# A change to a kernel

A Trainium2 kernel in raw Bass. Each change is traced through the code before it is run; then its result is given, and at the end why.

## The inputs

From the reference program:

~~~python
kernel_name = 'mk_conv_preact_d2_conv_nchw32_r2_8fecf5'
~~~

The reference program's inputs, by name, type and shape:

~~~text
x: float32 [8, 32, 192, 192]
L0_conv_w_off: float32 [64, 32, 3, 3]
L0_conv_b_off: float32 [64]
L0_conv_w_dcn: float32 [32, 32, 3, 3]
L0_conv_b_dcn: float32 [32]
L1_conv_w1: float32 [32, 64]
L1_conv_b1: float32 [64]
L1_conv_w2: float32 [64, 288]
L1_conv_b2: float32 [288]
~~~

## The kernel

This version passes the check below. Parts that the changes do not touch are left out, as marked.

~~~python
from contextlib import ExitStack
import numpy as np
import concourse.bass as bass
from concourse import mybir
F32 = mybir.dt.float32
BF16 = mybir.dt.bfloat16
U16 = mybir.dt.uint16
ALU = mybir.AluOpType
ACT = mybir.ActivationFunctionType
P = 128
C = 32
G = P // C
B, H, W = 8, 192, 192
HW = H * W
WP = W + 2
NB = 4
CHUNKS = H // (G * NB)
TOTAL = B * CHUNKS
HALF = NB // 2
N = NB * W
BLOCKS = H // G
HID = 64
EPS = 1e-5
CNT = HW // G
STILES = 8
SW = HW // G // STILES
XS, SS, YS, HS = 3, 3, 17, 4
ABOVE, MID, BELOW = 0, 1, 2
BANK = 512
Q = 2
CQ = C // Q
PAIRS = W // 2
PW = PAIRS + 2
OW = PAIRS + 1
DCN_STEP = 3
DW_STEP = 19
LAST = TOTAL - 1
TAIL = TOTAL - DW_STEP
TAPS = Q * 2 * 2 * 2
K_AVG, K_EYE, K_CEN = slice(0, P), slice(P, P + CQ), slice(P + CQ, P + CQ + TAPS)
K_SIGN = slice(P + CQ + TAPS, P + CQ + TAPS + 1)
K_ALL = P + CQ + TAPS + 1
SUMS, M_REL, M_SQ, V_ALL, V_EPS = slice(0, 2), *(slice(i, i + 1) for i in range(2, 6))
C_XM, C_OB, C_DB, C_YM, C_HID, C_TAP, C_WB = 0, 2, 4, 6, 8, 9, 9 + TAPS
BANDS = [(g, o) for o in range(2) for g in range(G) if 0 <= g - o <= 2]
LOADED, LOADED_LATE = 16 * 6, 16 * 5
X_STEPS, Y_STEPS = 7, 11
LERPS = 7
PADDED = 4
def x_dmas(n):
    return 3 + (n % CHUNKS in (0, CHUNKS - 1))
def s_dmas(n):
    return 2 + (n % CHUNKS % SS == 0) + 2 * (n % CHUNKS == CHUNKS - 1)
def r_dmas(n):
    return 1
def h_dmas(n):
    return 3 if n % CHUNKS == CHUNKS - 1 or n % YS == YS - 1 else 2
def ring(n, slots, dmas):
    return 16 * sum(dmas(m) for m in range(n % slots, n + 1, slots))
EDGES = 4
STAGED = -(-STILES * SW // (Q * PW))
def y_rows(b):
    return sum(2 + (CHUNKS * m % YS > (CHUNKS * m + CHUNKS - 1) % YS) for m in range(b))
def pads_set(n):
    b, j = divmod(n, CHUNKS)
    return PADDED * b + (min(j, 2) + 1 if j < CHUNKS - 1 else PADDED)
def split_cols(first):
    at = first // 2 if first % 2 else PAIRS + first // 2
    return slice(at, at + PAIRS)
def small_order():
    order = [("xm", 0), ("ob", 0)]
    for b in range(B + 1):
        if b:
            order += [("ym", b - 1), ("hid", b - 1), ("tap", b - 1), ("wb", b - 1)]
        if b + 1 < B:
            order += [("xm", b + 1), ("ob", b + 1)]
    return {key: i for i, key in enumerate(order)}
SMALL = small_order()
def block_kernel(nc, x, planes, w_off, b_off, w_dcn, b_dcn, w1, b1, w2, b2, consts, xr, w_edge, pivots, w1x, out):
    with ExitStack() as ctx:
        def sb(name, shape, dt=F32):
            return ctx.enter_context(nc.sbuf_tensor(name, shape, dt))
        def sem(name):
            return ctx.enter_context(nc.semaphore(name))
        xv = [sb(f"xv{s}", [P, 3, NB, WP]) for s in range(XS)]
        nb = [sb(f"nb{s}", [P, 3, NB, W]) for s in range(2)]
        du = [sb(f"du{s}", [P, NB, W]) for s in range(2)]
        dv = [sb(f"dv{s}", [P, NB, W]) for s in range(2)]
        mu = [sb(f"mu{s}", [P, NB, W], BF16) for s in range(2)]
        mv = [sb(f"mv{s}", [P, NB, W], BF16) for s in range(2)]
        sr = sb("sr", [P, SS * NB, WP])
        sh = sb("sh", [P, SS * NB, WP])
        yr = sb("yr", [P, YS * NB, Q, PW])
        yh = sb("yh", [P, HS * NB, Q, PW])
        yf = sb("yf", [P, 2, Q, PW])
        ypad = [sb(f"ypad{s}", [P, Q, PW]) for s in range(2)]
        ot = [sb(f"ot{s}", [P, NB, Q, OW]) for s in range(2)]
        st = [sb(f"st{s}", [P, SW]) for s in range(2)]
        junk = sb("junk", [P, N], BF16)
        wo = sb("wo", [P, 2, 3, 2 * C])
        wo_sum = sb("wo_sum", [P, 2, 2 * C])
        wd_sum = sb("wd_sum", [P, Q, C])
        mr = [sb(f"mr{s}", [P, 1]) for s in range(2)]
        wos = [sb(f"wos{s}", [P, 2, 3, 2 * C]) for s in range(2)]
        wd = sb("wd", [P, 3, Q, C])
        wds = [sb(f"wds{s}", [P, 3, Q, C]) for s in range(2)]
        wdc = sb("wdc", [P, 3, Q, C])
        wde = sb("wde", [P, 3, Q, C])
        rxs = sb("rxs", [P, 1])
        se = sb("se", [P, 2, WP])
        fe = sb("fe", [P, 2, WP])
        wy = [sb(f"wy{s}", [P, Q, 2, 2 * C]) for s in range(2)]
        w1r = sb("w1r", [P, Q, P])
        w2r = sb("w2r", [P, TAPS // 2, P])
        b2r = sb("b2r", [P, TAPS])
        b1c = sb("b1c", [P, 1])
# ... lines 117 to 119 left out
        zero = sb("zero", [P, 2 * WP])
# ... lines 121 to 126 left out
        half = sb("half", [P, 1])
# ... lines 128 to 149 left out
        z = ctx.enter_context(nc.psum_tensor("z", [P, 2, 2, BANK], F32))
        dc = ctx.enter_context(nc.psum_tensor("dc", [P, Q, BANK], F32))
        dw = ctx.enter_context(nc.psum_tensor("dw", [P, BANK], F32))
        sm = ctx.enter_context(nc.psum_tensor("sm", [P, BANK], F32))
# ... lines 154 to 159 left out
        x_in = [sem(f"x_in{s}") for s in range(XS)]
# ... lines 161 to 167 left out
        e_in = [sem(f"e_in{s}") for s in range(2)]
        o_out = [sem(f"o_out{s}") for s in range(2)]
        piv = sem("piv")
        centred = sem("centred")
        bo_half = sem("bo_half")
        st_used = sem("st_used")
        x_row = sem("x_row")
        y_row = sem("y_row")
        pads = sem("pads")
        s_pads = sem("s_pads")
        h_pads = sem("h_pads")
        off_mm = sem("off_mm")
        z_read = sem("z_read")
        mirror = sem("mirror")
        sided = sem("sided")
        prepped = sem("prepped")
        lerp = sem("lerp")
        x_free = sem("x_free")
        sampled = sem("sampled")
        dcn_mm = sem("dcn_mm")
        y_done = sem("y_done")
        y_sq = sem("y_sq")
        dw_mm = sem("dw_mm")
        o_done = sem("o_done")
        small = sem("small")
# ... lines 193 to 197 left out
        wo_ok = sem("wo_ok")
        wd_ok = sem("wd_ok")
        we_ok = sem("we_ok")
        w_sums = sem("w_sums")
# ... lines 202 to 204 left out
        lines = x.rearrange("b h c w -> b (h c) w")
        def blocks_of(b, first, count):
            return lines[b, first:first + P * count, :].rearrange("(k p) w -> p k w", p=P)
        def wait(eng, s, value):
            if value > 0:
                eng.wait_ge(s, value)
        def first_tile(t, i):
            return t[:].rearrange("p k q w -> p (k q w)")[:, SW * i:SW * (i + 1)]
        def s_at(n):
            return n % SS * NB
        def y_at(n):
            return n % YS * NB
        def h_at(n):
            return n % HS * NB
        def late(n):
            if n == LAST:
                spare = nb[0][:].rearrange("p v k w -> p (v k w)")[:, 0:NB * Q * PW]
                return spare.rearrange("p (k q w) -> p k q w", q=Q, w=PW)
            return yh[:, h_at(n):h_at(n) + NB]
        def dw_bank(c, q):
            return z[:, (c - TAIL) % 2, q, 0:NB * OW] if c >= TAIL else dw[:, 0:NB * OW]
        @block.sync
        def _(sp):
            def x_load(n):
                b, j = divmod(n, CHUNKS)
                k = j * NB
                wait(sp, x_free, n - XS + 1)
                v, done = xv[n % XS], x_in[n % XS]
                for view in range(3):
                    line, k0, k1 = P * k + C * (view - 1), 0, NB
                    if j == 0 and view == ABOVE:
                        sp.dma_start(v[C:P, view, 0, 1:W + 1], lines[b, 0:P - C, :]).then_inc(done, 16)
                        k0 = 1
                    if j == CHUNKS - 1 and view == BELOW:
                        sp.dma_start(v[0:P - C, view, NB - 1, 1:W + 1],
                                     lines[b, H * C - P + C:H * C, :]).then_inc(done, 16)
                        k1 = NB - 1
                    sp.dma_start(v[:, view, k0:k1, 1:W + 1],
                                 blocks_of(b, line + P * k0, k1 - k0)).then_inc(done, 16)
            def st_load(b, i):
                wait(sp, st_used, b * STILES + i - 1)
                if b == 1 and i == 0:
                    sp.wait_ge(first_sum, STILES)
                sp.dma_start(st[i % 2][:], planes[b, i]).then_inc(st_in[i % 2], 16)
            def s_shift(n):
                b, j = divmod(n, CHUNKS)
                k, done = s_at(n), s_sh[n % SS]
                sp.wait_ge(sampled, n + 1)
                sp.wait_ge(s_pads, SS * b + min(j + 1, SS))
                wait(sp, dcn_mm, 2 * (n - 2))
                lo, hi = slice(0, P // 2), slice(P // 2, P)
                sp.dma_start(sh[lo, k:k + NB, :], sr[hi, k:k + NB, :]).then_inc(done, 16)
                if j == 0:
                    sp.dma_start(se[hi, b % 2, :], sr[lo, k, :]).then_inc(se_in[b % 2], 16)
                    sp.dma_start(fe[2 * C:3 * C, b % 2, :], sr[0:C, k, :]).then_inc(done, 16)
                    sp.dma_start(sh[hi, k:k + NB - 1, :], sr[lo, k + 1:k + NB, :]).then_inc(done, 16)
                elif k == 0:
                    sp.dma_start(sh[hi, SS * NB - 1, :], sr[lo, 0, :]).then_inc(done, 16)
                    sp.dma_start(sh[hi, 0:NB - 1, :], sr[lo, 1:NB, :]).then_inc(done, 16)
                else:
                    sp.dma_start(sh[hi, k - 1:k + NB - 1, :], sr[lo, k:k + NB, :]).then_inc(done, 16)
                if j == CHUNKS - 1:
                    sp.wait_ge(se_in[b % 2], 16 * (b // 2 + 1))
                    sp.dma_start(sh[hi, k + NB - 1, :], se[hi, b % 2, :]).then_inc(done, 16)
                    sp.dma_start(fe[C:2 * C, b % 2, :], sr[P - C:P, k + NB - 1, :]).then_inc(done, 16)
            def y_shift(n):
                b, j = divmod(n, CHUNKS)
                k, to, done = y_at(n), late(n), y_end if n == LAST else y_sh[n % HS]
                lo, hi = slice(0, P // 2), slice(P // 2, P)
                if j == 0:
                    sp.wait_ge(y_row, y_rows(b + 1))
                    wait(sp, e_in[b % 2], EDGES * 16 * (b // 2))
                    sp.dma_start(yf[hi, b % 2], yr[lo, k]).then_inc(f_in[b % 2], 16)
                if n != LAST:
                    wait(sp, dw_mm, Q * (n - HS + 1))
                sp.dma_start(to[lo], yr[hi, k:k + NB]).then_inc(done, 16)
                if j == CHUNKS - 1:
                    sp.wait_ge(f_in[b % 2], 16 * (b // 2 + 1))
                    sp.dma_start(to[hi, 0:NB - 1], yr[lo, k + 1:k + NB]).then_inc(done, 16)
                    sp.dma_start(to[hi, NB - 1], yf[hi, b % 2]).then_inc(done, 16)
                elif n % YS == YS - 1:
                    sp.dma_start(to[hi, 0:NB - 1], yr[lo, k + 1:k + NB]).then_inc(done, 16)
                    sp.dma_start(to[hi, NB - 1], yr[lo, 0]).then_inc(done, 16)
                else:
                    sp.dma_start(to[hi], yr[lo, k + 1:k + NB + 1]).then_inc(done, 16)
            def store(n):
                b, j = divmod(n, CHUNKS)
                sp.wait_ge(o_done, 2 * (n + 1))
                sp.dma_start(out[b, :, NB * j:NB * j + NB], ot[n % 2][:]).then_inc(o_out[n % 2], 16)
# ... lines 294 to 321 left out
            y_shift(LAST)
            for n in range(TOTAL - CHUNKS + 1, LAST):
                y_shift(n)
                store(n - 3)
            for n in range(LAST - 3, TOTAL):
                store(n)
            for s in range(2):
                sp.wait_ge(o_out[s], 16 * TOTAL // 2)
        @block.tensor
        def _(pe):
            halves = (slice(0, 2 * C), slice(2 * C, P))
            quarters = [slice(C * g, C * g + C) for g in range(G)]
            def conv(acc, weights, whole, moved):
                for kx in range(3):
                    for m, view in zip(halves, (whole, moved)):
                        last = nc.tensor.matmul(acc[m], weights[:, kx, :], view[:, :, kx:kx + W],
                                                start=kx == 0, stop=kx == 2)
                return last
            def offsets(n, i):
                b, j = divmod(n, CHUNKS)
                v = xv[n % XS]
                if i == 0:
                    pe.wait_ge(x_in[n % XS], ring(n, XS, x_dmas))
                    pe.wait_ge(pads, pads_set(n))
                    if j == 0:
                        pe.wait_ge(wo_ok, b + 1)
                wait(pe, z_read, 2 * (n - 1) + i + 1)
                for h in range(2):
                    k = slice(HALF * h, HALF * h + HALF)
                    last = conv(z[:, i, h, 0:HALF * W], wos[b % 2][:, i], v[:, ABOVE, k, :], v[:, BELOW, k, :])
                last.then_inc(off_mm, 1)
            def deform(n, q):
                b, j = divmod(n, CHUNKS)
                k = s_at(n)
                if q == 0:
                    if j == 0:
                        pe.wait_ge(wd_ok, b + 1)
                    pe.wait_ge(s_sh[n % SS], ring(n, SS, s_dmas))
                    if j < CHUNKS - 1:
                        pe.wait_ge(s_sh[(n + 1) % SS], ring(n + 1, SS, s_dmas))
                    else:
                        pe.wait_ge(h_pads, 2 * b + 2)
                        pe.wait_ge(we_ok, b + 1)
                wait(pe, y_done, Q * (n - 1) + q + 1)
                weights = wds[b % 2]
                whole, moved = sr[:, k:k + NB], sh[:, k:k + NB]
                for kx in range(3):
                    for r, view in enumerate((whole, moved)):
                        for h in range(2):
                            m = slice(C * (2 * r + h), C * (2 * r + h) + C)
                            cols = split_cols(kx + h)
                            first, final = kx == 0, kx == 2
                            final = final and (r == 0 or j < CHUNKS - 1)
                            last = nc.tensor.matmul(dc[m, q, 0:NB * PAIRS], weights[:, kx, q], view[:, :, cols],
                                                    start=first, stop=final)
                if j == CHUNKS - 1:
                    n3 = (NB - 1) * PAIRS
                    for kx in range(3):
                        for h in range(2):
                            m = slice(C * (2 + h), C * (2 + h) + C)
                            last = nc.tensor.matmul(dc[m, q, n3:n3 + PAIRS], wde[:, kx, q],
                                                    fe[:, b % 2, split_cols(kx + h)], start=False, stop=kx == 2)
                last.then_inc(dcn_mm, 1)
            def depthwise(n, q):
                b, j = divmod(n, CHUNKS)
                if q == 0:
                    if j == 0:
                        pe.wait_ge(wy_ok, b + 1)
                    if n == LAST:
                        pe.wait_ge(y_end, 16 * h_dmas(n))
                    else:
                        pe.wait_ge(y_sh[n % HS], ring(n, HS, h_dmas))
                    if j == CHUNKS - 1:
                        pe.wait_ge(e_in[b % 2], 16 * EDGES * (b // 2 + 1))
                if n < TAIL:
                    wait(pe, o_done, Q * n + q)
                elif n < TAIL + 2:
                    pe.wait_ge(z_read, 2 * LAST + n - TAIL + 1)
                else:
                    pe.wait_ge(o_done, Q * (n - 2) + q + 1)
                acc, k = dw_bank(n, q), y_at(n)
                for t in range(2):
                    for m, view in zip(halves, (yr[:, k:k + NB, q], late(n)[:, :, q])):
                        last = nc.tensor.matmul(acc[m], wy[b % 2][:, q, t], view[:, :, t:t + OW],
                                                start=t == 0, stop=t == 1)
                last.then_inc(dw_mm, 1)
            def small_turn(what, b):
                wait(pe, small_rd, SMALL[what, b])
            def average(what, b, col, src):
                small_turn(what, b)
                for m in quarters:
                    last = nc.tensor.matmul(sm[m, col:col + src.shape[1]], kc[:, K_AVG][:, m], src, start=True, stop=True)
                last.then_inc(small, 1)
            def x_mean(b):
                pe.wait_ge(x_tot, b + 1)
                average("xm", b, C_XM, xn[:, SUMS])
            def idle_products(count):
                for _ in range(count):
                    nc.tensor.matmul(z[:, 0, 0, 0:HALF * W], zero[:, 0:P], zero[:, 0:HALF * W], start=True, stop=True)
            def x_biases(b):
                pe.wait_ge(mr_ok, 2 * b + 1)
                small_turn("ob", b)
                mean = mr[b % 2][:]
                for i in range(2):
                    for g, m in enumerate(quarters):
                        half = slice(C * (g % 2), C * (g % 2) + C)
                        nc.tensor.matmul(sm[m, C_OB + i:C_OB + i + 1], wo_sum[:, i, half], mean, start=True, stop=True)
                for q in range(Q):
                    for m in quarters:
                        last = nc.tensor.matmul(sm[m, C_DB + q:C_DB + q + 1], wd_sum[:, q], mean,
                                                start=True, stop=True)
                last.then_inc(small, 1)
            def y_means(b):
                pe.wait_ge(y_tot, b + 1)
                average("ym", b, C_YM, yn[:, 0:2])
            def hidden(b):
                pe.wait_ge(y_step, Y_STEPS * b + 8)
                if b == 0:
                    pe.wait_ge(loaded_late, LOADED_LATE)
                small_turn("hid", b)
                for m in quarters:
                    for q in range(Q):
                        nc.tensor.matmul(sm[m, C_HID:C_HID + 1], w1r[:, q, m], pooled[:, q:q + 1],
                                         start=q == 0, stop=False)
                    last = nc.tensor.matmul(sm[m, C_HID:C_HID + 1], w1xr[:, m], pooled_x[:], start=False, stop=True)
                last.then_inc(small, 1)
            def taps(b):
                small_turn("tap", b)
                for t in range(TAPS // 2):
                    for m in quarters:
                        last = nc.tensor.matmul(sm[m, C_TAP + t:C_TAP + TAPS:TAPS // 2], w2r[:, t, m], hid[:],
                                                start=True, stop=True)
                last.then_inc(small, 1)
            def y_bias(b):
                pe.wait_ge(wy_ok, b + 1)
                small_turn("wb", b)
                for q in range(Q):
                    for t in range(2):
                        for g, m in enumerate(quarters):
                            half = slice(C * (g % 2), C * (g % 2) + C)
                            last = nc.tensor.matmul(sm[m, C_WB + q:C_WB + q + 1], wy[b % 2][:, q, t, half], my_neg[:],
                                                    start=t == 0, stop=t == 1)
                last.then_inc(small, 1)
            pe.wait_ge(cleared, 5)
            pe.wait_ge(first_in[STILES - 3], 16)
            idle_products(4)
            pe.wait_ge(loaded, LOADED)
            x_mean(0)
            idle_products(2)
            x_biases(0)
            for i in range(TOTAL):
                b, o = divmod(i, CHUNKS)
                c, d = i - DW_STEP, i - DCN_STEP
                if b and o == 7:
                    y_bias(b - 1)
                if c >= 0:
                    depthwise(c, 0)
                offsets(i, 0)
                offsets(i, 1)
                if c >= 0:
                    depthwise(c, 1)
                if d >= 0:
                    deform(d, 0)
                if b and o == 5:
                    taps(b - 1)
                if d >= 0:
                    deform(d, 1)
                if b and o == 3:
                    y_means(b - 1)
                if b and o == 4:
                    hidden(b - 1)
# ... lines 493 to 497 left out
            def depthwise_both(n):
                for q in range(Q):
                    depthwise(n, q)
            def deform_both(n):
                for q in range(Q):
                    deform(n, q)
# ... lines 504 to 520 left out
        def _(act):
            def offset(n, i):
                b, j = divmod(n, CHUNKS)
                s = n % 2
                d = (du, dv)[i][s]
                act.wait_ge(off_mm, 2 * n + i + 1)
                wait(act, sampled, n - 1)
                nc.scalar.activation(d[:].rearrange("p (h k) w -> p h (k w)", h=2),
                                     z[:, i, :, 0:HALF * W], ACT.Tanh, bias=ob[b % 2][:, i:i + 1], scale=0.5)\
                    .then_inc(z_read, 1)
                act.wait_ge(z_read, 2 * n + i + 1)
            def side(n, i):
                s = n % 2
                nc.scalar.activation((mu, mv)[i][s][:], (du, dv)[i][s][:], ACT.Relu, scale=-1.0)\
                    .then_inc(prepped, 1)
                if i == 1 and n % CHUNKS in (0, CHUNKS - 1):
                    mirror_row(n)
            def size(n, i):
                d = (du, dv)[i][n % 2]
                nc.scalar.activation(d[:], d[:], ACT.Abs, scale=0.5).then_inc(prepped, 1)
            def sides(n):
                s, v = n % 2, xv[n % XS]
                act.wait_ge(x_in[n % XS], ring(n, XS, x_dmas))
                act.wait_ge(pads, pads_set(n))
                wait(act, sampled, n - 1)
                nc.scalar.activation(nb[s][:, :, :, 1:W], v[:, :, :, 1:W], ACT.Copy)
                nc.scalar.activation(nb[s][:, :, :, 0:1], v[:, :, :, 2:3], ACT.Copy).then_inc(sided, 1)
            def mirror_row(n):
                top = n % CHUNKS == 0
                q, k = (slice(0, C), 0) if top else (slice(P - C, P), NB - 1)
                act.wait_ge(prepped, 4 * n + 3)
                kw = dict(func=ACT.Identity, bias=half[q]) if top else dict(func=ACT.Copy)
                nc.scalar.activation(out=mv[n % 2][q, k, :], in_=zero[q, 0:W], **kw).then_inc(mirror, 1)
            def finish(n, h):
                act.wait_ge(dw_mm, 2 * n + h + 1)
                if h == 0:
                    wait(act, o_out[n % 2], 16 * (n // 2))
                nc.scalar.activation(ot[n % 2][:, :, h], dw_bank(n, h).rearrange("p (k w) -> p k w", w=OW),
                                     ACT.Identity, bias=wb[:, h:h + 1]).then_inc(o_done, 1)
            def x_sums(b, i):
                s = i % 2
                act.wait_ge(st_in[s], (b - 1) * (16 * STILES // 2) + 16 * (i // 2 + 1))
                nc.scalar.activation(st[s][:], st[s][:], ACT.Identity, bias=npiv[:, b:b + 1],
                                     accum_out=xs1[:, i:i + 1]).then_inc(centred, 1)
                act.wait_ge(centred, (b - 1) * STILES + i + 1)
                nc.scalar.activation(st[s][:], st[s][:], ACT.Square,
                                     accum_out=xs2[:, i:i + 1]).then_inc(st_used, 1)
# ... lines 568 to 579 left out
            def y_square(n):
                b, j = divmod(n, CHUNKS)
                k = y_at(n)
                act.wait_ge(r_in[n % YS], ring(n, YS, r_dmas))
                wait(act, y_sq, n)
                nc.scalar.activation(junk[:].rearrange("p (k q w) -> p k q w", q=Q, w=PAIRS),
                                     yr[:, k:k + NB, :, 1:PAIRS + 1], ACT.Square, bias=nmx[b % 2][:], accum_out=ys2[b % 2][:, j:j + 1])\
                    .then_inc(y_sq, 1)
            def totals(first, second, to_first, to_second, signal):
                nc.scalar.activation(first, first, ACT.Identity, scale=1.0 / CNT, accum_out=to_first)
                nc.scalar.activation(second, second, ACT.Identity, scale=1.0 / CNT,
                                     accum_out=to_second).then_inc(signal, 1)
            def x_totals(b):
                act.wait_ge(st_used, (b + 1) * STILES)
                totals(xs1[:], xs2[:], xn[:, 0:1], xn[:, 1:2], x_tot)
            def y_totals(b):
                act.wait_ge(y_sq, (b + 1) * CHUNKS)
                sums = ys1[b % 2]
                nc.scalar.activation(yj[:, 0:Q], sums[:], ACT.Identity, scale=1.0 / CNT, accum_out=yn[:, 0:1])
                for q in range(Q):
                    nc.scalar.activation(yj[:, Q + q], sums[:, q], ACT.Identity, scale=Q / CNT,
                                         accum_out=ymq[:, q:q + 1])
                nc.scalar.activation(ys2[b % 2][:], ys2[b % 2][:], ACT.Identity, scale=1.0 / CNT,
                                     accum_out=yn[:, 1:2]).then_inc(y_tot, 1)
            def read(what, b, dst, src, func=ACT.Identity, **kw):
                act.wait_ge(small, SMALL[what, b] + 1)
                nc.scalar.activation(dst, src, func, **kw).then_inc(small_rd, 1)
            def hidden_read(b):
                act.wait_ge(small, SMALL["hid", b] + 1)
                for half_of, m in enumerate((slice(0, HID), slice(HID, P))):
                    last = nc.scalar.activation(hid[m, half_of:half_of + 1], sm[m, C_HID:C_HID + 1], ACT.Relu,
                                                bias=b1c[m], scale=1.0 / (2 * G))
                last.then_inc(small_rd, 1)
# ... lines 613 to 676 left out
            def finish_both(n):
                for q in range(Q):
                    finish(n, q)
# ... lines 680 to 704 left out
        def _(dve):
            def select(n):
# ... lines 707 to 709 left out
                dve.wait_ge(sided, n + 1)
                dve.wait_ge(prepped, 4 * n + 1)
                m3 = mu[s][:].bitcast(U16).unsqueeze(1).to_broadcast([P, 3, NB, W])
                nc.vector.copy_predicated(q[:, :, :, 1:W - 1], m3[:, :, :, 1:W - 1],
                                          v[:, :, :, 3:W + 1]).then_inc(lerp, 1)
                m1 = mv[s][:].bitcast(U16)
                dve.wait_ge(prepped, 4 * n + 3)
                if j in (0, CHUNKS - 1):
                    dve.wait_ge(mirror, 2 * b + 1 + (j > 0))
                dve.wait_ge(lerp, at + 1)
                nc.vector.copy_predicated(v[:, ABOVE, :, 1:W + 1], m1, v[:, BELOW, :, 1:W + 1]).then_inc(lerp, 1)
                nc.vector.copy_predicated(q[:, ABOVE], m1, q[:, BELOW]).then_inc(lerp, 1)
            def blend(n):
                s, v, q, k = n % 2, xv[n % XS], nb[n % 2], s_at(n)
                at = n * LERPS
                two, own = q[:, ABOVE:MID + 1], v[:, ABOVE:MID + 1, :, 1:W + 1]
                u2 = du[s][:].unsqueeze(1).to_broadcast([P, 2, NB, W])
                dve.wait_ge(lerp, at + 3)
                nc.vector.tensor_tensor(two, two, own, ALU.subtract).then_inc(lerp, 1)
                dve.wait_ge(lerp, at + 4)
                dve.wait_ge(prepped, 4 * n + 4)
                nc.vector.tensor_tensor(two, two, u2, ALU.mult).then_inc(lerp, 1)
                dve.wait_ge(lerp, at + 5)
                nc.vector.tensor_tensor(two, two, own, ALU.add).then_inc(x_free, 1)
                dve.wait_ge(x_free, n + 1)
                nc.vector.tensor_tensor(q[:, ABOVE], q[:, ABOVE], q[:, MID], ALU.subtract).then_inc(lerp, 1)
                dve.wait_ge(lerp, at + 6)
                nc.vector.tensor_tensor(q[:, ABOVE], q[:, ABOVE], dv[s][:], ALU.mult).then_inc(lerp, 1)
                wait(dve, dcn_mm, 2 * (n - 2))
                if n >= SS:
                    dve.wait_ge(s_sh[n % SS], ring(n - SS, SS, s_dmas))
                dve.wait_ge(lerp, at + 7)
                by_parity = sr[:, k:k + NB].rearrange("p k (e w) -> p k e w", e=2)[:, :, :, 0:PAIRS]
                side, own = (q[:, view].rearrange("p k (w e) -> p k e w", e=2) for view in (ABOVE, MID))
                nc.vector.tensor_tensor(by_parity, side, own, ALU.add).then_inc(sampled, 1)
            dve.wait_ge(cleared, 5)
            dve.wait_ge(piv, 1)
            for i in range(STILES):
                dve.wait_ge(first_in[i], 16)
                wait(dve, first_sum, i)
                nc.vector.scalar_tensor_tensor(
                    out=st[0][:], in0=first_tile(yr, i), scalar=npiv[:, 0:1],
                    in1=zero[:, 0:1].to_broadcast([P, SW]), op0=ALU.add, op1=ALU.add,
                    accum_out=xs1[:, i:i + 1]).then_inc(first_sum, 1)
            dve.wait_ge(x_step, 2)
            top, v, m = slice(0, C), xv[0], mx[0]
            nc.vector.tensor_scalar(v[top, ABOVE, 0, 1:W + 1], zero[top, 0:W], m[top], None, ALU.add)\
                .then_inc(x_row, 1)
            dve.wait_ge(x_row, 1)
            for view in (ABOVE, BELOW):
                last = nc.vector.tensor_scalar(v[:, view, :, 0:WP:WP - 1],
                                               zero[:, 0:2 * NB].rearrange("p (k e) -> p k e", e=2), m[:], None,
                                               ALU.add)
            last.then_inc(pads, 1)
            dve.wait_ge(loaded, LOADED)
            dve.wait_ge(x_step, X_STEPS)
            nc.vector.tensor_scalar(wos[0][:], wo[:], rx[:], None, ALU.mult).then_inc(wo_ok, 1)
            for i in range(TOTAL):
                select(i)
                blend(i)
        @block.gpsimd
        def _(pool):
            ts, tt = nc.gpsimd.tensor_scalar, nc.gpsimd.tensor_tensor
            def x_norm(b):
                at = b * X_STEPS
                mean = mvx[:, 0:1]
                pool.wait_ge(small_rd, SMALL["xm", b] + 1)
                tt(mx[b % 2][:], mean, npiv[:, b:b + 1], ALU.subtract).then_inc(x_step, 1)
                tt(nmx[b % 2][:], npiv[:, b:b + 1], mean, ALU.subtract).then_inc(x_step, 1)
                tt(xn[:, M_SQ], mean, mean, ALU.mult).then_inc(x_step, 1)
                pool.wait_ge(x_step, at + 3)
                tt(xn[:, V_ALL], mvx[:, 1:2], xn[:, M_SQ], ALU.subtract).then_inc(x_step, 1)
                pool.wait_ge(x_step, at + 4)
                ts(xn[:, V_EPS], xn[:, V_ALL], EPS, None, ALU.add).then_inc(x_step, 1)
                pool.wait_ge(x_step, at + 5)
                tt(rx[:], xn[:, V_EPS], half[:], ALU.pow).then_inc(x_step, 1)
                tt(xdev[b % 2][:], xn[:, 0:1], mean, ALU.subtract).then_inc(x_step, 1)
                pool.wait_ge(x_step, at + 7)
            def x_weights(b):
                tt(mr[b % 2][:], nmx[b % 2][:], rx[:], ALU.mult).then_inc(mr_ok, 1)
                tt(rxs[:], kc[:, K_SIGN], rx[:], ALU.mult).then_inc(mr_ok, 1)
                if b >= 2:
                    pool.wait_ge(off_mm, 2 * CHUNKS * (b - 1))
                if b:
                    ts(wos[b % 2][:], wo[:], rx[:], None, ALU.mult).then_inc(wo_ok, 1)
                if b >= 2:
                    pool.wait_ge(dcn_mm, 2 * CHUNKS * (b - 1))
                ts(wds[b % 2][:], wd[:], rx[:], None, ALU.mult).then_inc(wd_ok, 1)
            def edge_weights(b):
                wait(pool, dcn_mm, Q * CHUNKS * b)
                pool.wait_ge(mr_ok, 2 * b + 2)
                ts(wde[:], wdc[:], rxs[:], None, ALU.mult).then_inc(we_ok, 1)
                pool.wait_ge(we_ok, b + 1)
            def set_pads(n):
                b, j = divmod(n, CHUNKS)
                v, m = xv[n % XS], mx[b % 2]
                wait(pool, off_mm, 2 * (n - XS + 1))
                if j in (0, CHUNKS - 1):
                    wait(pool, x_free, n - XS + 1)
                    if j > 0 and b + 1 < B:
                        pool.wait_ge(x_step, X_STEPS * (b + 2))
                    elif j > 0:
                        pool.wait_ge(wy_ok, b)
                    q, view, k = (slice(0, C), ABOVE, 0) if j == 0 else (slice(P - C, P), BELOW, NB - 1)
                    ts(v[q, view, k, 1:W + 1], zero[q, 0:W], m[q], None, ALU.add).then_inc(x_row, 1)
                    pool.wait_ge(x_row, 2 * b + (1 if j == 0 else 2))
                if j == CHUNKS - 1:
                    pool.sem_inc(pads, 1)
                    return
                for view in (ABOVE, BELOW):
                    last = ts(v[:, view, :, 0:WP:WP - 1],
                              zero[:, 0:2 * NB].rearrange("p (k e) -> p k e", e=2), m[:], None, ALU.add)
                last.then_inc(pads, 1)
            def set_s_pads(n):
                b = n // CHUNKS
                k = s_at(n)
                wait(pool, dcn_mm, 2 * (n - SS + 1))
                ts(sr[:, k:k + NB, PAIRS:WP:OW], zero[:, 0:2 * NB].rearrange("p (k e) -> p k e", e=2),
                   mx[b % 2][:], None, ALU.add).then_inc(s_pads, 1)
            def set_edges(b):
                if b >= 2:
                    pool.wait_ge(dcn_mm, Q * CHUNKS * (b - 1))
                pool.wait_ge(pads, pads_set(CHUNKS * b + 2))
                for at, q in enumerate((slice(0, C), slice(P - C, P))):
                    ts(fe[q, b % 2, :], zero[q, 0:WP], mx[b % 2][q], None, ALU.add).then_inc(h_pads, 1)
                    pool.wait_ge(h_pads, 2 * b + at + 1)
            def y_norm(b):
                at = b * Y_STEPS
                pool.wait_ge(small_rd, SMALL["ym", b] + 1)
                tt(my[:], mvy[:, 0:1], mx[b % 2][:], ALU.add).then_inc(y_step, 1)
                tt(yn[:, M_SQ], mvy[:, 0:1], mvy[:, 0:1], ALU.mult).then_inc(y_step, 1)
                pool.wait_ge(y_step, at + 2)
                tt(yn[:, V_ALL], mvy[:, 1:2], yn[:, M_SQ], ALU.subtract).then_inc(y_step, 1)
                pool.wait_ge(y_step, at + 3)
                ts(yn[:, V_EPS], yn[:, V_ALL], EPS, None, ALU.add).then_inc(y_step, 1)
                pool.wait_ge(y_step, at + 4)
                tt(ry[:], yn[:, V_EPS], half[:], ALU.pow).then_inc(y_step, 1)
                tt(pooled[:], ymq[:], mvy[:, 0:1].to_broadcast([P, Q]), ALU.subtract).then_inc(y_step, 1)
                pool.wait_ge(y_step, at + 6)
                ts(pooled[:], pooled[:], ry[:], None, ALU.mult).then_inc(y_step, 1)
                ts(pooled_x[:], xdev[b % 2][:], ry[:], float(Q), ALU.mult, ALU.mult).then_inc(y_step, 1)
                ts(my_neg[:], my[:], -1.0, None, ALU.mult)
            def set_y_pads(b):
                first, last = CHUNKS * b, CHUNKS * b + CHUNKS - 1
                runs = [(y_at(first), y_at(last) + NB)]
                if y_at(last) < y_at(first):
                    runs = [(y_at(first), YS * NB), (0, y_at(last) + NB)]
                for k0, k1 in runs:
                    ts(yr[:, k0:k1, :, 0:PW:PW - 1].rearrange("p k q e -> p (k q) e"),
                       zero[:, 0:2 * Q * (k1 - k0)].rearrange("p (k e) -> p k e", e=2),
                       my[:], None, ALU.add).then_inc(y_row, 1)
                wait(pool, e_in[b % 2], 16 * EDGES * (b // 2))
                ts(ypad[b % 2][:].rearrange("p q w -> p (q w)"), zero[:, 0:Q * PW], my[:], None,
                   ALU.add).then_inc(y_row, 1)
            def set_y_edges(b):
                n = CHUNKS * b + CHUNKS - 1
# ... lines 866 to 869 left out
                else:
                    pool.wait_ge(y_sh[n % HS], ring(n, HS, h_dmas))
                for p0 in (P - 3 * CQ, P - CQ):
                    pool.dma_start(yr[p0:p0 + CQ, k], ypad[b % 2][p0:p0 + CQ]).then_inc(e_in[b % 2], 16)
                for p0 in (0, C):
                    pool.dma_start(to[p0:p0 + CQ, NB - 1], ypad[b % 2][p0:p0 + CQ]).then_inc(e_in[b % 2], 16)
            def y_weights(b):
                at = b * Y_STEPS
                pool.wait_ge(small_rd, SMALL["tap", b] + 1)
                tt(tap[:], tapr[:], b2r[:], ALU.add).then_inc(y_step, 1)
                pool.wait_ge(y_step, at + 9)
                ts(tap[:], tap[:], ry[:], None, ALU.mult).then_inc(y_step, 1)
                pool.wait_ge(y_step, at + 10)
                tt(tap[:], tap[:], kc[:, K_CEN], ALU.add).then_inc(y_step, 1)
                pool.wait_ge(y_step, at + 11)
                if b >= 2:
                    pool.wait_ge(dw_mm, 2 * CHUNKS * (b - 1))
# ... lines 887 to 889 left out
            def add_residual(n):
                b, j = divmod(n, CHUNKS)
                k = y_at(n)
                pool.wait_ge(y_done, Q * (n + 1))
                pool.dma_start(yr[:, k:k + NB], xr[b, j], accum_op=ALU.add).then_inc(r_in[n % YS], 16)
            nc.gpsimd.memset(zero[:], 0.0).then_inc(cleared, 1)
            nc.gpsimd.memset(half[:], -0.5).then_inc(cleared, 1)
            nc.gpsimd.memset(hid[:], 0.0).then_inc(cleared, 1)
            nc.gpsimd.memset(yr[:].rearrange("p k q w -> p (k q w)")[:, STILES * SW:STAGED * Q * PW], 0.0).then_inc(cleared, 1)
            nc.gpsimd.memset(yr[:, STAGED:, :, 0:PW:PW - 1].rearrange("p k q e -> p (k q) e"), 0.0).then_inc(cleared, 1)
            for t, a in ((kc, consts), (wo, w_off), (bo, b_off), (wd, w_dcn), (bd, b_dcn), (wdc, w_edge)):
                pool.dma_start(t[:], a).then_inc(loaded, 16)
            pool.wait_ge(pv_in, 16)
            ts(npiv[:], pv[:], -1.0, None, ALU.mult).then_inc(piv, 1)
            pool.wait_ge(cleared, 5)
            pool.wait_ge(loaded, LOADED)
            tt(wo_sum[:], wo[:, :, 0], wo[:, :, 1], ALU.add).then_inc(w_sums, 1)
            tt(wd_sum[:], wd[:, 0], wd[:, 1], ALU.add).then_inc(w_sums, 1)
            pool.wait_ge(w_sums, 2)
            tt(wo_sum[:], wo_sum[:], wo[:, :, 2], ALU.add).then_inc(w_sums, 1)
            tt(wd_sum[:], wd_sum[:], wd[:, 2], ALU.add).then_inc(w_sums, 1)
            pool.wait_ge(w_sums, 4)
            x_norm(0)
            x_weights(0)
            pool.wait_ge(pads, 1)
            for i in range(TOTAL):
                b, o = divmod(i, CHUNKS)
                if i > DCN_STEP:
                    add_residual(i - DCN_STEP - 1)
                if o == 0:
                    if b == 0:
                        set_pads(i + 1)
# ... lines 922 to 953 left out
def finish_out(got):
    got = np.asarray(got).reshape(B, 2, 2, 2, CQ, BLOCKS, Q, OW)
    image = np.empty((B, CQ, Q, BLOCKS, 2, 2, PAIRS, 2), got.dtype)
    for h in range(2):
        image[..., h] = got[:, :, 1 - h, ..., h:h + PAIRS].transpose(0, 3, 5, 4, 1, 2, 6)
    return np.roll(image.reshape(B, C, H, W), 2, axis=2)
def kernel(x, L0_conv_w_off, L0_conv_b_off, L0_conv_w_dcn, L0_conv_b_dcn, L1_conv_w1, L1_conv_b1,
# ... lines 961 to 966 left out
    order = np.arange(C).reshape(CQ, Q).T.reshape(C)
# ... lines 968 to 971 left out
    asc = np.ascontiguousarray
    def bands(taps):
        full = np.zeros((G, *taps.shape[1:-1], 2, C), taps.dtype)
        for g, o in BANDS:
            full[g, ..., o, :] = taps[g - o]
        return full.reshape(P, *taps.shape[2:-1], 2 * C)
# ... lines 978 to 981 left out
    for at, (q, t, h, o) in enumerate(np.ndindex(Q, 2, 2, 2)):
        ky, kx = 2 * pr + po - o, 2 * t + ph - h
        on = (ky >= 0) & (ky <= 2) & (kx >= 0) & (kx <= 2)
# ... lines 985 to 988 left out
    xc = asc(np.asarray(x)[:, order])
    w_dcn = bands(asc(L0_conv_w_dcn)[order][:, order].transpose(2, 1, 3, 0))
    w_edge = np.zeros((G, C, 3, Q, 2, CQ), np.float32)
    by_row = w_dcn.reshape(G, C, 3, 2, Q, CQ)
    w_edge[2, ..., 0, :] = w_edge[3, ..., 0, :] = by_row[2, ..., 0, :, :]
    w_edge[1, ..., 1, :] = w_edge[0, ..., 1, :] = by_row[1, ..., 1, :, :]
    rows = np.roll(np.asarray(x), -1, axis=2).reshape(B, CQ, Q, CHUNKS, NB, 2, 2, PAIRS, 2)
    xr = np.zeros((B, CHUNKS, 2, 2, 2, CQ, NB, Q, PW), np.float32)
    xr[..., 1:PAIRS + 1] = rows.transpose(0, 3, 5, 8, 6, 1, 4, 2, 7)
    arrays = {
        "x": asc(xc.transpose(0, 2, 1, 3)),
        "planes": asc(xc.reshape(B, C, G, STILES, SW).transpose(0, 3, 2, 1, 4)).reshape(B, STILES, P, SW),
        "w_off": bands(asc(L0_conv_w_off).reshape(C, 2, C, 3, 3)[order][:, :, order].transpose(3, 2, 1, 4, 0)),
        "b_off": asc(np.tile(asc(L0_conv_b_off).reshape(C, 2)[order], (G, 1))),
        "w_dcn": asc(w_dcn.reshape(P, 3, 2, Q, CQ).transpose(0, 1, 3, 2, 4)).reshape(P, 3, Q, C),
        "b_dcn": asc(asc(L0_conv_b_dcn).reshape(CQ, Q)[pc]),
        "w1": asc(np.tile(asc(L1_conv_w1).reshape(CQ, Q, HID)[pc], (1, 1, 2))),
        "b1": asc(np.tile(asc(L1_conv_b1), 2)).reshape(P, 1),
        "w2": w2.reshape(P, TAPS // 2, P),
        "b2": b2,
        "consts": consts,
        "xr": xr.reshape(B, CHUNKS, P, NB, Q, PW),
        "w_edge": w_edge.reshape(P, 3, Q, C),
        "pivots": asc(np.tile(np.asarray(x)[:, ::Q, 0, 0].T, (P // CQ, 1))),
        "w1x": asc(np.tile(asc(L1_conv_w1).reshape(CQ, Q, HID)[pc, po], (1, 2))),
# ... lines 1014 to 1016 left out
    args = [nc.dram_tensor(name, a.shape, mybir.dt.from_np(a.dtype), kind="ExternalInput").ap()
            for name, a in maps.items()]
    out = nc.dram_tensor("out", (B, P, BLOCKS, Q, OW), F32, kind="ExternalOutput").ap()
# ... lines 1020 to 1023 left out
~~~

## The check

Each version is built for the chip and then run in the instruction-level simulator with its race detector on. The run must end, and the outputs must be finite and agree with the reference within bounds. A version can fail by a data race, a semaphore race, a deadlock, NaN or inf, wrong values, a read of memory that it has not written, or a refusal by the build. The simulator fills memory that was never written with NaN and refuses most reads of bytes that still belong to an earlier tile. The race detector takes semaphore waits and drains, with what follows from them, as order. Queue order serves between TensorE's matmuls and transposes, except in the row-tile case below; on another engine it does not order a compute instruction's write after an earlier compute instruction's read, whatever the distance. It also counts as data races, when nothing orders them, two engines on one PSUM bank and 32-partition quadrant, reads included; two matmuls from different row tiles of one tiling mode into one bank and quadrant; and two Pool instructions in which different Q7 cores both read or both write the same 16 partitions, the cores being counted from each operand's start partition. A wait on an engine's compute instruction covers its earlier compute instructions. Most reads of SBUF or PSUM bytes last written under another tensor's name are refused, padding included.

## Change 1, to the kernel above

~~~diff
--- before.py
+++ after.py
@@ -1,3 +1,4 @@
+import itertools
 from contextlib import ExitStack
 import numpy as np
 import concourse.bass as bass
@@ -23,6 +24,7 @@
 EPS = 1e-5
 CNT = HW // G
 STILES = 8
+SLOTS = NB + 1
 SW = HW // G // STILES
 XS, SS, YS, HS = 3, 3, 17, 4
 ABOVE, MID, BELOW = 0, 1, 2
@@ -48,7 +50,7 @@
 LERPS = 7
 PADDED = 4
 def x_dmas(n):
-    return 3 + (n % CHUNKS in (0, CHUNKS - 1))
+    return 5
 def s_dmas(n):
     return 2 + (n % CHUNKS % SS == 0) + 2 * (n % CHUNKS == CHUNKS - 1)
 def r_dmas(n):
@@ -67,6 +69,34 @@
 def split_cols(first):
     at = first // 2 if first % 2 else PAIRS + first // 2
     return slice(at, at + PAIRS)
+def tap_plan():
+    at = {ABOVE: 0, MID: SLOTS, BELOW: 2 * SLOTS}
+    plan = {}
+    for row in range(G):
+        source = {(g, g + view - row): at[view]
+                  for g in range(G) for view in (ABOVE, MID, BELOW) if 0 <= g + view - row <= 2}
+        if row == 0:
+            source[G - 1, 0] = at[MID] - 1
+        if row == G - 1:
+            source[0, 2] = at[MID] + 1
+        taps = sorted(itertools.product(range(3), range(3)), key=lambda t: sum(ky == t[0] for _, ky in source))
+        for bank in range(4):
+            room = [2 + (g == bank) for g in range(G)]
+            used = [[] for _ in range(G)]
+            def place(i):
+                if i == len(taps):
+                    return True
+                ky, kx = taps[i]
+                for g in sorted(range(G), key=lambda g: sum(a == g for a, _ in source)):
+                    if (g, ky) in source and len(used[g]) < room[g]:
+                        used[g].append((source[g, ky], ky, kx))
+                        if place(i + 1):
+                            return True
+                        used[g].pop()
+                return False
+            assert place(0)
+            plan[row, bank] = used
+    return plan
 def small_order():
     order = [("xm", 0), ("ob", 0)]
     for b in range(B + 1):
@@ -82,7 +112,9 @@
             return ctx.enter_context(nc.sbuf_tensor(name, shape, dt))
         def sem(name):
             return ctx.enter_context(nc.semaphore(name))
-        xv = [sb(f"xv{s}", [P, 3, NB, WP]) for s in range(XS)]
+        xs = [sb(f"xv{s}", [P, 3, SLOTS, WP]) for s in range(XS)]
+        xv = [t[:, :, 0:NB, :] for t in xs]
+        xf = [t[:].rearrange("p v k w -> p (v k) w") for t in xs]
         nb = [sb(f"nb{s}", [P, 3, NB, W]) for s in range(2)]
         du = [sb(f"du{s}", [P, NB, W]) for s in range(2)]
         dv = [sb(f"dv{s}", [P, NB, W]) for s in range(2)]
@@ -97,11 +129,11 @@
         ot = [sb(f"ot{s}", [P, NB, Q, OW]) for s in range(2)]
         st = [sb(f"st{s}", [P, SW]) for s in range(2)]
         junk = sb("junk", [P, N], BF16)
-        wo = sb("wo", [P, 2, 3, 2 * C])
-        wo_sum = sb("wo_sum", [P, 2, 2 * C])
+        wo = sb("wo", [P, 2, 9, C])
+        wo_sum = sb("wo_sum", [P, 2, 3, C])
         wd_sum = sb("wd_sum", [P, Q, C])
         mr = [sb(f"mr{s}", [P, 1]) for s in range(2)]
-        wos = [sb(f"wos{s}", [P, 2, 3, 2 * C]) for s in range(2)]
+        wos = [sb(f"wos{s}", [P, 2, 9, C]) for s in range(2)]
         wd = sb("wd", [P, 3, Q, C])
         wds = [sb(f"wds{s}", [P, 3, Q, C]) for s in range(2)]
         wdc = sb("wdc", [P, 3, Q, C])
@@ -177,6 +209,7 @@
         s_pads = sem("s_pads")
         h_pads = sem("h_pads")
         off_mm = sem("off_mm")
+        z_turn = sem("z_turn")
         z_read = sem("z_read")
         mirror = sem("mirror")
         sided = sem("sided")
@@ -241,6 +274,12 @@
                         k1 = NB - 1
                     sp.dma_start(v[:, view, k0:k1, 1:W + 1],
                                  blocks_of(b, line + P * k0, k1 - k0)).then_inc(done, 16)
+                if j > 0:
+                    sp.dma_start(xf[n % XS][P - C:P, SLOTS - 1, 1:W + 1],
+                                 lines[b, P * k - C:P * k, :]).then_inc(done, 16)
+                if j < CHUNKS - 1:
+                    sp.dma_start(xf[n % XS][0:C, SLOTS + NB, 1:W + 1],
+                                 lines[b, P * (k + NB):P * (k + NB) + C, :]).then_inc(done, 16)
             def st_load(b, i):
                 wait(sp, st_used, b * STILES + i - 1)
                 if b == 1 and i == 0:
@@ -331,25 +370,32 @@
         def _(pe):
             halves = (slice(0, 2 * C), slice(2 * C, P))
             quarters = [slice(C * g, C * g + C) for g in range(G)]
-            def conv(acc, weights, whole, moved):
-                for kx in range(3):
-                    for m, view in zip(halves, (whole, moved)):
-                        last = nc.tensor.matmul(acc[m], weights[:, kx, :], view[:, :, kx:kx + W],
-                                                start=kx == 0, stop=kx == 2)
-                return last
-            def offsets(n, i):
-                b, j = divmod(n, CHUNKS)
-                v = xv[n % XS]
-                if i == 0:
+            plan = tap_plan()
+            def offsets(n, phase):
+                b, j = divmod(n, CHUNKS)
+                v = xf[n % XS]
+                if phase == 0:
                     pe.wait_ge(x_in[n % XS], ring(n, XS, x_dmas))
                     pe.wait_ge(pads, pads_set(n))
                     if j == 0:
                         pe.wait_ge(wo_ok, b + 1)
-                wait(pe, z_read, 2 * (n - 1) + i + 1)
-                for h in range(2):
-                    k = slice(HALF * h, HALF * h + HALF)
-                    last = conv(z[:, i, h, 0:HALF * W], wos[b % 2][:, i], v[:, ABOVE, k, :], v[:, BELOW, k, :])
-                last.then_inc(off_mm, 1)
+                    wait(pe, z_read, 2 * n)
+                else:
+                    pe.wait_ge(z_turn, 3 * n + phase)
+                for t in range(3 if phase == 0 else 2):
+                    for g, rows in enumerate(quarters):
+                        bank = (g + phase) % 4
+                        i, h = divmod(bank, 2)
+                        for m in range(G):
+                            at, ky, kx = plan[m, bank][g][t]
+                            last = nc.tensor.matmul(z[quarters[m], i, h, 0:HALF * W],
+                                                    wos[b % 2][rows, i, 3 * ky + kx],
+                                                    v[rows, at + HALF * h:at + HALF * h + HALF, kx:kx + W],
+                                                    start=phase == 0 and t == 0, stop=phase == 3 and t == 1)
+                if phase < 3:
+                    last.then_inc(z_turn, 1)
+                else:
+                    last.then_inc(off_mm, 2)
             def deform(n, q):
                 b, j = divmod(n, CHUNKS)
                 k = s_at(n)
@@ -423,9 +469,10 @@
                 small_turn("ob", b)
                 mean = mr[b % 2][:]
                 for i in range(2):
-                    for g, m in enumerate(quarters):
-                        half = slice(C * (g % 2), C * (g % 2) + C)
-                        nc.tensor.matmul(sm[m, C_OB + i:C_OB + i + 1], wo_sum[:, i, half], mean, start=True, stop=True)
+                    for m in quarters:
+                        for ky in range(3):
+                            nc.tensor.matmul(sm[m, C_OB + i:C_OB + i + 1], wo_sum[0:C, i, ky], mean[0:C],
+                                             start=ky == 0, stop=ky == 2)
                 for q in range(Q):
                     for m in quarters:
                         last = nc.tensor.matmul(sm[m, C_DB + q:C_DB + q + 1], wd_sum[:, q], mean,
@@ -476,8 +523,8 @@
                     y_bias(b - 1)
                 if c >= 0:
                     depthwise(c, 0)
-                offsets(i, 0)
-                offsets(i, 1)
+                for phase in range(4):
+                    offsets(i, phase)
                 if c >= 0:
                     depthwise(c, 1)
                 if d >= 0:
@@ -755,12 +802,12 @@
             top, v, m = slice(0, C), xv[0], mx[0]
             nc.vector.tensor_scalar(v[top, ABOVE, 0, 1:W + 1], zero[top, 0:W], m[top], None, ALU.add)\
                 .then_inc(x_row, 1)
-            dve.wait_ge(x_row, 1)
-            for view in (ABOVE, BELOW):
-                last = nc.vector.tensor_scalar(v[:, view, :, 0:WP:WP - 1],
-                                               zero[:, 0:2 * NB].rearrange("p (k e) -> p k e", e=2), m[:], None,
-                                               ALU.add)
-            last.then_inc(pads, 1)
+            nc.vector.tensor_scalar(xf[0][P - C:P, SLOTS - 1, 1:W + 1], zero[P - C:P, 0:W], m[P - C:P], None,
+                                    ALU.add).then_inc(x_row, 1)
+            dve.wait_ge(x_row, 2)
+            nc.vector.tensor_scalar(xf[0][:, 0:3 * SLOTS, 0:WP:WP - 1],
+                                    zero[:, 0:6 * SLOTS].rearrange("p (k e) -> p k e", e=2), m[:], None,
+                                    ALU.add).then_inc(pads, 1)
             dve.wait_ge(loaded, LOADED)
             dve.wait_ge(x_step, X_STEPS)
             nc.vector.tensor_scalar(wos[0][:], wo[:], rx[:], None, ALU.mult).then_inc(wo_ok, 1)
@@ -810,16 +857,17 @@
                         pool.wait_ge(x_step, X_STEPS * (b + 2))
                     elif j > 0:
                         pool.wait_ge(wy_ok, b)
-                    q, view, k = (slice(0, C), ABOVE, 0) if j == 0 else (slice(P - C, P), BELOW, NB - 1)
+                    top, end = slice(0, C), slice(P - C, P)
+                    q, view, k = (top, ABOVE, 0) if j == 0 else (end, BELOW, NB - 1)
+                    r, at = (end, SLOTS - 1) if j == 0 else (top, SLOTS + NB)
                     ts(v[q, view, k, 1:W + 1], zero[q, 0:W], m[q], None, ALU.add).then_inc(x_row, 1)
-                    pool.wait_ge(x_row, 2 * b + (1 if j == 0 else 2))
+                    ts(xf[n % XS][r, at, 1:W + 1], zero[r, 0:W], m[r], None, ALU.add).then_inc(x_row, 1)
+                    pool.wait_ge(x_row, 4 * b + (2 if j == 0 else 4))
                 if j == CHUNKS - 1:
                     pool.sem_inc(pads, 1)
                     return
-                for view in (ABOVE, BELOW):
-                    last = ts(v[:, view, :, 0:WP:WP - 1],
-                              zero[:, 0:2 * NB].rearrange("p (k e) -> p k e", e=2), m[:], None, ALU.add)
-                last.then_inc(pads, 1)
+                ts(xf[n % XS][:, 0:3 * SLOTS, 0:WP:WP - 1], zero[:, 0:6 * SLOTS].rearrange("p (k e) -> p k e", e=2),
+                   m[:], None, ALU.add).then_inc(pads, 1)
             def set_s_pads(n):
                 b = n // CHUNKS
                 k = s_at(n)
@@ -903,10 +951,11 @@
             ts(npiv[:], pv[:], -1.0, None, ALU.mult).then_inc(piv, 1)
             pool.wait_ge(cleared, 5)
             pool.wait_ge(loaded, LOADED)
-            tt(wo_sum[:], wo[:, :, 0], wo[:, :, 1], ALU.add).then_inc(w_sums, 1)
+            by_row = wo[:].rearrange("p i (y x) c -> p i y x c", x=3)
+            tt(wo_sum[:], by_row[:, :, :, 0], by_row[:, :, :, 1], ALU.add).then_inc(w_sums, 1)
             tt(wd_sum[:], wd[:, 0], wd[:, 1], ALU.add).then_inc(w_sums, 1)
             pool.wait_ge(w_sums, 2)
-            tt(wo_sum[:], wo_sum[:], wo[:, :, 2], ALU.add).then_inc(w_sums, 1)
+            tt(wo_sum[:], wo_sum[:], by_row[:, :, :, 2], ALU.add).then_inc(w_sums, 1)
             tt(wd_sum[:], wd_sum[:], wd[:, 2], ALU.add).then_inc(w_sums, 1)
             pool.wait_ge(w_sums, 4)
             x_norm(0)
@@ -998,7 +1047,8 @@
     arrays = {
         "x": asc(xc.transpose(0, 2, 1, 3)),
         "planes": asc(xc.reshape(B, C, G, STILES, SW).transpose(0, 3, 2, 1, 4)).reshape(B, STILES, P, SW),
-        "w_off": bands(asc(L0_conv_w_off).reshape(C, 2, C, 3, 3)[order][:, :, order].transpose(3, 2, 1, 4, 0)),
+        "w_off": asc(np.tile(asc(L0_conv_w_off).reshape(C, 2, C, 3, 3)[order][:, :, order]
+                             .transpose(2, 1, 3, 4, 0).reshape(C, 2, 9, C), (G, 1, 1, 1))),
         "b_off": asc(np.tile(asc(L0_conv_b_off).reshape(C, 2)[order], (G, 1))),
         "w_dcn": asc(w_dcn.reshape(P, 3, 2, Q, CQ).transpose(0, 1, 3, 2, 4)).reshape(P, 3, Q, C),
         "b_dcn": asc(asc(L0_conv_b_dcn).reshape(CQ, Q)[pc]),
~~~

### Trace

1. Diff inventory.
- `SLOTS = 5`; `x_dmas` becomes the constant 5.
- `tap_plan` chooses (slot, ky, kx) per output row, bank and row group.
- `xs` gains a fifth slot per view; `xv` is its first four slots, `xf` the flat 15.
- `wo`, `wos` become [P,2,9,C]; `wo_sum` becomes [P,2,3,C].
- New semaphore `z_turn`.
- `x_load` adds up to two DMAs, to slots 4 and 9.
- `offsets` becomes four phases of 32x32 matmuls over the four `z` banks; `off_mm` rises by 2 at once.
- `x_biases` uses 32 rows and three ky.
- DVE start-up and `set_pads` fill extra rows and all 15 slots' edge columns; `x_row` counts double.
- Pool sums `by_row`; the host tiles `w_off`.

2. DMA counts. CHUNKS = 12, TOTAL = 96. Chunk j=0: three views, one split, one extra at slot 9: 5. A middle j: 3 + 2 = 5. j=11: 3 + 1 + 1 (slot 4) = 5. `ring` with 5 agrees everywhere.

3. Do the plan's slots hold the right rows? Group g, view v holds row 4k+g+v-1, and output row r with tap ky needs 4k+r+ky-1, so ky = g+v-r, as written. Row 0 adds (3, ky 0) at MID-1 = slot 4: row 4(k-1)+3 = 4k-1, right. Row 3 adds (0, ky 2) at MID+1: row 4k+4, right. For h=0 the first reads slots 4,5 and for h=1 slots 6,7; the second reads 6,7 and 8,9. Slots 4 (group 3) and 9 (group 0) are exactly those loaded or filled.

4. Can `assert place(0)` fail? Each bank needs 9 taps from rooms 2,2,2,3, all filled. Row 0, bank 2: g2 takes three ky 2, g3 two ky 0, g1 two ky 1, g0 one ky 0 and one ky 1. Bank 3: g3 three ky 0, g2 two ky 2, and g0 and g1 share three ky 1 and one ky 2. Banks 0 and 1: after g3 and g2 the rest is 1, 3, 1, which g0 and g1 hold. Row 1, bank 3: g3 three ky 2, g2 two ky 1, g0 and g1 three ky 0 and one ky 1. The other banks of row 1 have g3 on two ky 2 and leave more freedom; rows 2 and 3 mirror. Backtracking finds a filling.

5. PSUM banks. Within a phase group g writes bank (g+phase)%4, so the four row tiles are on four banks. Does the next phase collide? Phases 0, 1, 2 each add 1 to `z_turn`; phase 1 of n waits 3n+1, phase 3 waits 3n+3: n=0 gives 1, 2, 3; n=95 gives 286, 287, 288. Each wait is for the last matmul, which covers earlier ones; the Trainium skill's TensorE page also has matmuls complete in program order. Between chunks phase 0 waits `z_read` 2n, after ACT has read both halves of n-1. Closed.

6. Accumulation flags. Phase 0 has g = bank, room 3, and t=0 carries `start`. It is first in that bank and quadrant; the PSUM page of the Trainium skill has such a matmul clear only the bits of its bank and written quadrants. Later phases use two taps each: 3+2+2+2 = 9. The four m write different quadrants.

7. `last.then_inc(off_mm, 2)`. ACT waits 2n+1 and 2n+2; both are met after phase 3. Pool's 2*(n-XS+1) and 24*(b-1) keep their meaning. Deadlock? Phase 0 of n needs ACT's second read of n-1, which the old `offsets(n, 1)` needed too, with no other PE work between. At the tail `depthwise` in `z` waits 2*LAST+1 and +2, after all phases. The Trainium skill speaks of compute increments of 1; whether 2 is refused is not shown.

8. Slot reuse. PE now reads MID. `x_load` waits `x_free`, which follows `prepped`, ACT's offset and `off_mm`, so those reads are over. DVE writes only ABOVE of `v`, after `prepped` 4n+3.

9. Fresh memory. Edge columns 0 and 193 of all 15 slots are set for chunk 0 by DVE and for j=0,1,2 by Pool; 12 is a multiple of 3, so later chunks inherit them. `zero` has 388 columns against 30. Row -1 (slot 4) and row 192 (slot 9) get the mean. ACT and DVE read columns 1 to 192, so the new MID edge writes overlap none of their reads.

10. `x_row`: four per batch. b=0 j=0 is DVE's two, then Pool waits 4; b=1 waits 6 and 8. Consistent.

11. Pool cores. At j=0 the new `ts` on partitions 96 to 127 counts its cores from 96. Does an earlier full-width Pool instruction clash on partitions 96 to 127? `x_norm` ends with `pool.wait_ge(x_step, at + 7)`, which covers older ones, and the following full-width write waits `x_row`. The call order is left out (lines 922 to 953), so some risk stays.

12. Operands and biases. `own` in `blend` now has three free dimensions, as `side` already has. Host `w_off` is c, i, 9, o tiled four times: (128,2,9,32), matching `wo`. `x_biases` sums ky over 32 channels of the mean, equal to the old band sum, all on row tile 0. Only matmul starts at 0/32/64/96 occur.

13. Space. Printed tensors total about 199,960 bytes; `kc` and `w1xr` add about 1,200, the rest look like columns. About 208 KiB is 212,992, so it appears to fit.

14. Weighing: no certain fault. The riskiest new access is row tiles sharing `z` banks across phases, closed by `pe.wait_ge(z_turn, 3 * n + phase)`; the Pool end-slice write is the remaining doubt. The forecast is a pass.

Verdict before the run: it passes the check (chance of passing: 75 in 100).

### Result

The version passed the check. It also gave the right result on a Trainium2 chip.

## Why change 1 passed

A near version failed with a data race:

~~~text
PsumBankConflict: PSUM bank conflict (core 0): PE WRITE(z) and the earlier PE WRITE(z) both use PSUM bank 0, partitions 0-31, and nothing orders them: the earlier instruction is PE instruction #43 and engine PE is only synchronized with PE instructions through #8. PSUM collision: two Tensor Engine matmuls from different row tiles (stationary operands at SBUF partitions 0 and 96, tiling mode 32x32) write the same PSUM bank quadrant (partitions 0-31 and 0-31) without ordering. The PE array runs different row tiles of one tiling mode concurrently; on trn2 this is NRT error 1004 (PSUM_COLLISION) at 4 or more fp32 columns per matmul and silently wrong sums at 1-2 columns.
[cut]
~~~

From that version to this one:

~~~diff
--- before.py
+++ after.py
@@ -210,4 +210,5 @@
         h_pads = sem("h_pads")
         off_mm = sem("off_mm")
+        z_turn = sem("z_turn")
         z_read = sem("z_read")
         mirror = sem("mirror")
@@ -371,25 +372,29 @@
             quarters = [slice(C * g, C * g + C) for g in range(G)]
             plan = tap_plan()
-            def offsets(n):
+            def offsets(n, phase):
                 b, j = divmod(n, CHUNKS)
                 v = xf[n % XS]
-                pe.wait_ge(x_in[n % XS], ring(n, XS, x_dmas))
-                pe.wait_ge(pads, pads_set(n))
-                if j == 0:
-                    pe.wait_ge(wo_ok, b + 1)
-                wait(pe, z_read, 2 * n)
-                for t in range(9):
-                    for turn in range(G):
-                        g = (-t - turn) % G
-                        bank = (g + t) % 4
+                if phase == 0:
+                    pe.wait_ge(x_in[n % XS], ring(n, XS, x_dmas))
+                    pe.wait_ge(pads, pads_set(n))
+                    if j == 0:
+                        pe.wait_ge(wo_ok, b + 1)
+                    wait(pe, z_read, 2 * n)
+                else:
+                    pe.wait_ge(z_turn, 3 * n + phase)
+                for t in range(3 if phase == 0 else 2):
+                    for g, rows in enumerate(quarters):
+                        bank = (g + phase) % 4
                         i, h = divmod(bank, 2)
-                        rows = quarters[g]
                         for m in range(G):
-                            at, ky, kx = plan[m, bank][g][t // 4]
+                            at, ky, kx = plan[m, bank][g][t]
                             last = nc.tensor.matmul(z[quarters[m], i, h, 0:HALF * W],
                                                     wos[b % 2][rows, i, 3 * ky + kx],
                                                     v[rows, at + HALF * h:at + HALF * h + HALF, kx:kx + W],
-                                                    start=t == 0, stop=t == 8)
-                last.then_inc(off_mm, 2)
+                                                    start=phase == 0 and t == 0, stop=phase == 3 and t == 1)
+                if phase < 3:
+                    last.then_inc(z_turn, 1)
+                else:
+                    last.then_inc(off_mm, 2)
             def deform(n, q):
                 b, j = divmod(n, CHUNKS)
@@ -519,5 +524,6 @@
                 if c >= 0:
                     depthwise(c, 0)
-                offsets(i)
+                for phase in range(4):
+                    offsets(i, phase)
                 if c >= 0:
                     depthwise(c, 1)
~~~

The fragile place is the four `z` banks, which 32x32 matmuls from all four row groups now fill. The rule is in the message and on the Trainium skill's PSUM page: TensorE writes from different row tiles of one tiling mode into one bank and quadrant need synchronisation by software.

Inside a phase `bank = (g + phase) % 4` gives each row group its own bank, so writes sharing a bank come from one row tile. Between phases the bank changes owner, and `pe.wait_ge(z_turn, 3 * n + phase)` waits for the previous phase's last matmul, which covers its earlier ones. Across chunks `wait(pe, z_read, 2 * n)` does this.

The near version had the same rotation, `bank = (g + t) % 4`, without that wait. At t=0, g=0 writes bank 0; at t=1, g=3 does, as (3+1)%4 = 0. The message names row tiles 0 and 96, bank 0, partitions 0-31: likely this pair at m=0, sixteen matmuls apart. It reports PE synchronised only through #8. The passing version groups the products by phase and puts `z_turn` between owners. The message gives error 1004 on trn2 at 4 or more columns; these have 384. The near version on a chip: not run.

The trace in hindsight. Step 5 decided it: it found the bank rotation and the `z_turn` wait at 1, 2, 3 and 286, 287, 288, which recount correctly.

False: step 8, "DVE writes only ABOVE of `v`". The start-up write `xf[0][:, 0:3 * SLOTS, 0:WP:WP - 1]` also sets the edge columns of MID and BELOW, as step 9 says; it comes before `pads`, so nothing breaks.
Step 13, "about 199,960": the printed tensors add up to 200,044 bytes.

Step 11 leaned on the left-out Pool call order, and step 13 on unseen tensors. The result settles the build's acceptance of the `off_mm` increment of 2, the space, and, for the race detector, the end-slice Pool write.

To carry over. When a matmul is split into row tiles of one tiling mode that take turns on shared PSUM banks and quadrants, check that each change of a bank's owner has a wait that covers the previous owner's matmuls, or an explicit drain, since TensorE queue order does not cover different row tiles of one tiling mode in one bank and quadrant.
